# A change to a kernel

A Trainium2 kernel in raw Bass. Each change is traced through the code before it is run; then its result is given, and at the end why.

## The inputs

The reference program's inputs, by name, type and shape:

~~~text
x: float32 [32, 128, 128]
ctx_1024: float32 [32, 77, 128]
L0_xattn_Wq: float32 [128, 128]
L0_xattn_bq: float32 [128]
L0_xattn_Wk: float32 [128, 128]
L0_xattn_bk: float32 [128]
L0_xattn_Wv: float32 [128, 128]
L0_xattn_bv: float32 [128]
L0_xattn_Wo: float32 [128, 128]
L0_xattn_bo: float32 [128]
L0_ffn_Wg: float32 [8, 128]
L0_ffn_W1: float32 [8, 256, 128]
L0_ffn_b1: float32 [8, 256]
L0_ffn_W2: float32 [8, 256, 128]
L0_ffn_b2: float32 [8, 256]
L0_ffn_W3: float32 [8, 128, 256]
L0_ffn_b3: float32 [8, 128]
L1_xattn_Wq: float32 [128, 128]
L1_xattn_bq: float32 [128]
L1_xattn_Wk: float32 [128, 128]
L1_xattn_bk: float32 [128]
L1_xattn_Wv: float32 [128, 128]
L1_xattn_bv: float32 [128]
L1_xattn_Wp: float32 [128, 128]
L1_xattn_bp: float32 [128]
L1_ffn_rW: float32 [128, 8]
L1_ffn_rb: float32 [8]
L1_ffn_W1: float32 [8, 128, 512]
L1_ffn_b1: float32 [8, 512]
L1_ffn_W2: float32 [8, 512, 128]
L1_ffn_b2: float32 [8, 128]
L1_ffn_sW1: float32 [2, 128, 512]
L1_ffn_sb1: float32 [2, 512]
L1_ffn_sW2: float32 [2, 512, 128]
L1_ffn_sb2: float32 [2, 128]
~~~

## The kernel

This version passes the check below. Parts that the changes do not touch are left out, as marked.

~~~python
import numpy as np
import concourse.bass as bass
from concourse import mybir
from contextlib import ExitStack
F32 = mybir.dt.float32
F32R = mybir.dt.float32r
BF16 = mybir.dt.bfloat16
F16 = mybir.dt.float16
I32 = mybir.dt.int32
ALU = mybir.AluOpType
ACT = mybir.ActivationFunctionType
AX = mybir.AxisListType
P = 128
NT = 32
NK = 77
H = 16
DH = P // H
HG = 4
NG = H // HG
E = 8
TOPK = 2
NSH = 2
NPAIR = NT * TOPK
BLK = 256
NB = (NPAIR * P + E * (BLK - 1)) // BLK
# ... lines 26 to 34 left out
NWB = 5
NXR = 8
AHEAD = NXR - 2
NYB = 4
NQ = -(-2 * NB // NYB)
ROW = P + 2
NTOK = NT * P
PITCH = NTOK + BLK
ND = NB - TOPK * NTOK // BLK
NPAD = E + ND
GT = 4
NGRP = NT // GT
CT = GT
NCH = NT // CT
NPS = CT * TOPK
HALF = H // 2
SPAN = HALF * NK
NCK = -(-SPAN // P)
VB = 2 * 6 * 32
V_STAGE = 2 * GT * VB
KVC = P + 2 * H
NC1S = NSH * (F1 // P)
SCALE = float(1.0 / np.sqrt(np.float32(DH)))
EPS = 1e-5
BIG = 3.0e38
K_ID = 0
K_TRI = K_ID + P
K_PAIR = K_TRI + P
K_SAME = K_PAIR + P
K_BD = K_SAME + P
K_H16 = K_BD + P
K_H4 = K_H16 + H
K_REV = K_H4 + HG
K_LT = K_REV + E
K_LE = K_LT + E * E
K_TILE = K_LE + E * E
K_BASE = K_TILE + NB
K_N = K_BASE + E
D_X = GT * 6 * 32
D_N = D_X + GT * P
def constants():
    c = np.zeros((P, K_N), np.float32)
    i = np.arange(P)
    c[:, K_ID:K_TRI] = np.eye(P)
    c[:, K_TRI:K_PAIR] = i[:, None] < i[None, :]
    same = i[:, None] % E == i[None, :] % E
    c[:, K_PAIR:K_SAME] = same & (i[:, None] // E < i[None, :] // E)
    c[:, K_SAME:K_BD] = same
    c[:, K_BD:K_H16] = i[:, None] // DH == i[None, :] // DH
    c[:, K_H16:K_H4] = i[:, None] // DH == np.arange(H)
    c[:, K_H4:K_REV] = i[:, None] // DH % HG == np.arange(HG)
    e = np.arange(E)
# ... lines 87 to 93 stand in the diff
    return b % 3 + 2 * (b // 3)
def value_pieces():
    out = []
    for h in range(HALF):
        for c in range(NCK):
            f0, f1 = max(h * NK, c * P), min((h + 1) * NK, (c + 1) * P)
            if f0 < f1:
                b = 3 * (h // HG) + c - 2 * (h // HG)
                out.append((h, f0 - h * NK, f1 - h * NK, f0 - c * P, b * 32 + h % HG * DH))
    return out
NVP = len(value_pieces())
CX_FIRST, CX_MID, CX_LAST = range(2), range(2, 4), range(4, NGRP)
def spread_constants():
    c = np.zeros((P, D_N), np.float32)
    k, f = np.arange(P), np.arange(P)
    for t in range(GT):
        for b in range(6):
            for r in range(P):
                h = (P * chunk_of(b) + r) // NK
                if h // HG == b // 3:
                    at = (t * 6 + b) * 32 + t * HG + h % HG
                    c[r, [at, at + 16]] = 1.0
        src = 32 * (f // 32) + HG * t + f % 32 // DH
        c[:, D_X + t * P:D_X + (t + 1) * P] = k[:, None] == src[None, :]
    return c
def after(eng, sem, count):
    if isinstance(count, int) and count <= 0:
        return
    eng.wait_ge(sem, count)
def live(n):
    return 0 <= n < NGRP
W_K0 = 4
W_Q0 = W_K0 + P
W_HEAD = W_Q0 + P
W_V0 = W_HEAD
W_O0 = W_V0 + P
W_R0 = W_O0 + P
W_Q1 = W_R0 + E
# ... lines 132 to 136 left out
def build(nc, a, out):
    ctx = ExitStack()
    with ctx:
        sems = {}
        def S(name):
            if name not in sems:
                sems[name] = ctx.enter_context(nc.semaphore(name))
            return sems[name]
        def sb(name, shape, dt=F32):
            return ctx.enter_context(nc.sbuf_tensor(name, shape, dt))
        x_sb = sb("x_sb", [P, NT, P])
        xa = sb("xa", [P, NT, TOPK, ROW])
        ids = sb("ids", [P, NPAIR], I32)
        w_all = sb("w_all", [P, NWB * WMAX])
        w_blk = [w_all[:, i * WMAX:(i + 1) * WMAX] for i in range(NWB)]
        w_sh = sb("w_sh", [P, WSC])
        sb2 = sb("sb2", [P, 1])
        cst = sb("cst", [P, K_N])
# ... lines 155 to 161 left out
        tri = sb("tri", [P, P], BF16)
        pairm = sb("pairm", [P, P], BF16)
        same = sb("same", [P, P], BF16)
        ones_b = sb("ones_b", [P, 1], BF16)
        ones_row = sb("ones_row", [1, P])
        ident = cst[:, K_ID:K_TRI]
        kvm_all = sb("kvm_all", [P, NT * KVC])
        wide = [sb(f"wide{g}", [P, 512]) for g in range(NG)]
        smax = [sb(f"smax{i}", [P, 2 * HG]) for i in range(2)]
        sm = [sb(f"sm{i}", [P, NCK * P]) for i in range(2)]
        kf4 = sb("kf4", [P, GT * NK])
        rden = sb("rden", [P, P])
        rdx = sb("rdx", [P, GT * P])
        cxm = sb("cxm", [P, 3, GT * H])
        lent = [sb(f"lent{i}", [P, 1024])[:] for i in range(2)]
        lg = sb("lg", [P, NT, E])
        lg2 = sb("lg2", [P, CT, E])
        eqs = sb("eqs", [P, CT, E])
        top = sb("top", [P, TOPK, CT])
        first = sb("first", [P, TOPK, CT])
        high_ = [sb(f"high{i}", [P, CT], I32) for i in range(2)]
        oh = sb("oh", [P, NT, TOPK, E], BF16)
        delta = [sb(f"delta{i}", [P, CT]) for i in range(2)]
        exd = [sb(f"exd{i}", [P, CT]) for i in range(2)]
        wsum = sb("wsum", [P, CT])
        gate = [xa[:, :, c, P + 1:P + 2].rearrange("p t o -> p (t o)") for c in range(TOPK)]
        csum = sb("csum", [P, NCH, P], BF16)
        cnt = sb("cnt", [P, E])
        cnt_i = sb("cnt_i", [P, E], I32)
        til_i = sb("til_i", [P, E], I32)
        til = sb("til", [P, E])
        tmp64 = sb("tmp64", [P, 2, E, E])
        t_end = sb("t_end", [P, E])
        tail_i = sb("tail_i", [1, E], I32)
        tail = sb("tail", [1, E])
        eblk = sb("eblk", [1, NB])
        posn = sb("posn", [P, TOPK * CT, E])
        slot = sb("slot", [P, TOPK * CT])
# ... lines 200 to 207 stand in the diff
        hg = [sb(f"hg{i}", [P, NC0, BLK]) for i in range(2)]
        hT = [sb(f"hT{i}", [P, NC1, BLK]) for i in range(2)]
        ysb = [sb(f"ysb{i}", [P, 2, P]) for i in range(NYB)]
        xeT_all = sb("xeT_all", [P, NT * P])
        hS = [sb(f"hS{i}", [P, GT * P]) for i in range(4)]
        cxk = wide + hS
        yS = [sb(f"yS{i}", [P, GT * P]) for i in range(2)]
        ctx_all = xeT_all[:, 0:NT * NK]
        dcst = xeT_all[:, NT * NK:NT * NK + D_N]
        pT = [[w[:] for w in ws] for ws in (wide, hS)]
        kblk = [[b[i][:].rearrange("p c n -> p (c n)")[:, k * HG * NK:(k + 1) * HG * NK]
                 for b, k in ((hT, 0), (hT, 1), (hT, 2), (hg, 0))] for i in range(2)]
        qT4 = yS
        xn0, xnT0, oT0, xeT0 = lent[0][:, 0:512], lent[0][:, 512:1024], lent[1][:, 0:512], lent[1][:, 512:1024]
        xn4, xnT4 = (hT[0][:, 2 * i:2 * i + 2, :].rearrange("p c n -> p (c n)") for i in range(2))
        oT4 = hT[1][:, 0:2, :].rearrange("p c n -> p (c n)")
        qb4, e4, eT4, o4 = (w[:] for w in wide)
        fmax4 = sb("fmax4", [P, GT * H])
        frec4 = sb("frec4", [P, GT, 2 * H])
        bns = [sb(f"bns{w}", [P, GT, 6]) for w in range(2)]
        mv4 = [sb(f"mv4{w}", [P, GT, 2]) for w in range(2)]
        ve4 = [sb(f"ve4{w}", [P, GT]) for w in range(2)]
        rstd4 = [sb(f"rstd4{w}", [P, GT]) for w in range(2)]
        nmr4 = [sb(f"nmr4{w}", [P, GT]) for w in range(2)]
        ebase = sb("ebase", [P, GT])
        half4 = sb("half4", [P, GT])
        pairs = [ctx.enter_context(nc.psum_tensor(f"pair{i}", [P, 1024], F32)) for i in range(2)]
        high = [ctx.enter_context(nc.psum_tensor(f"bank{i}", [P, 512], F32)) for i in range(4, 8)]
        bank = [p[:, i * 512:(i + 1) * 512] for p in pairs for i in range(2)] + high
        nums = pairs[1][:].rearrange("p (t c) -> p t c", t=GT)
        xs_dram = [nc.dram_tensor(f"xs_sorted{l}", (E * PITCH + ND * BLK, ROW), F32).ap() for l in range(2)]
        y_dram = [nc.dram_tensor(f"y_tok{l}", (TOPK * NTOK + NPAD * BLK, P), F32).ap() for l in range(2)]
        block = ctx.enter_context(nc.Block())
        def vm(u, t):
            at = (GT * (u % 2) + t) * VB
            return w_all[:, at:at + VB]
        def value_stage(u):
            at = V_STAGE + u % 2 * GT * P
            return w_all[0:NK, at:at + GT * P]
# ... lines 247 to 251 left out
            return bank[6 + l]
        def chunk(w, c, n):
            return w[:, c * n:(c + 1) * n]
        @block.sync
        def _(sp):
            def inputs(t0, t1, name):
                sp.dma_start(x_sb[:, t0:t1, :], a["x"][t0:t1].rearrange("b s d -> s b d")).then_inc(S(name), 16)
            def row(i, n, name):
                sp.dma_start(bias[:, i, :], a[n].partition_broadcast(P)).then_inc(S(name), 16)
            def contexts(t0, t1, name):
                sp.dma_start(ctx_all[:, t0 * NK:t1 * NK].rearrange("d (t k) -> d t k", k=NK),
                             a["ctxT"][t0:t1].rearrange("t d k -> d t k")).then_inc(S(name), 16)
            inputs(0, GT, "x_in0")
            contexts(0, GT, "ctx_in0")
            sp.dma_start(wa[:, 0:W_HEAD], a["wa"][:, 0:W_HEAD]).then_inc(S("head_in"), 16)
            sp.dma_start(cst[:], a["cst"]).then_inc(S("cst_in"), 16)
            sp.dma_start(wa[:, W_HEAD:W_N], a["wa"][:, W_HEAD:W_N]).then_inc(S("wa_in"), 16)
            row(1, "bo0", "bias_in0")
            row(3, "bk1", "bias_in0")
            inputs(GT, 2 * GT, "x_in1")
            sp.dma_start(dcst, a["dcst"]).then_inc(S("dcst_in"), 16)
            contexts(GT, NT, "ctx_in")
            inputs(2 * GT, NT, "x_in")
            row(2, "bq1", "bias_in1")
            row(5, "bp1", "bias_in1")
            sp.dma_start(rb[:], a["rb"].partition_broadcast(P)).then_inc(S("bias_in1"), 16)
            def values(u):
                sp.wait_ge(S("v_kept"), u + 1)
                after(sp, S("pvn_done"), GT * (u - 1))
                at = GT * (u % 2) * VB
                blocks = w_all[:, at:at + GT * VB].rearrange("p (x c) -> p x c", c=VB // 2)
                stage = value_stage(u).rearrange("k (x c) -> k x c", c=P // 2)
                for h, k0, k1, r0, col in value_pieces():
                    sp.dma_start(blocks[r0:r0 + k1 - k0, :, col:col + DH], stage[k0:k1, :, h * DH:(h + 1) * DH])\
                        .then_inc(S("vm_ready"), 16)
            values(0)
            sp.dma_start(ids[:], a["ids"]).then_inc(S("ids_in"), 16)
            sp.dma_start(w_sh[:], a["ws"]).then_inc(S("ws_in"), 16)
# ... lines 290 to 296 stand in the diff
                wsrc = a[f"w{l}"]
                wc = (W0C, W1C)[l]
                def block_weights(u):
                    after(sp, S("y_sum"), u - NWB + 1)
                    b = u - l * NB
                    e = sp.value_load(e_i[0:1, 0, b:b + 1], min_val=0, max_val=E - 1)
                    sp.dma_start(w_blk[u % NWB][:, 0:wc], wsrc[bass.ds(e, 1)].rearrange("o p c -> p (o c)"))\
                        .then_inc(S(f"w_in{u % NWB}"), 16)
                def block_rows(u):
# ... lines 306 to 311 stand in the diff
                    r = sp.value_load(tail_i[0:1, k:k + 1], min_val=0, max_val=(E - 1) * PITCH + NTOK)
                    sp.dma_start(xs_dram[l][bass.ds(r, BLK), :], a["pads"][k]).then_inc(S("xs_padded"), 16)
                u0, u1 = l * NB, (l + 1) * NB
                sp.wait_ge(S("tails"), l + 1)
# ... lines 316 to 329 stand in the diff
                    if u + AHEAD < u1:
                        block_rows(u + AHEAD)
                sp.wait_ge(S("low_set"), l + 1)
                landed = [sp.value_load(low_i[0:1, k:k + 1], min_val=2 * 16, max_val=2 * 16 * NQ) for k in range(NYB)]
                for k in range(NYB):
                    sp.wait_ge(S(f"y_out{k}"), landed[k])
                results(l, 0, "low_in")
                for k in range(NYB):
                    sp.wait_ge(S(f"y_out{k}"), 2 * 16 * len(range(k, u1, NYB)))
                results(l, 1, "high_in")
            def results(l, c, name):
                for g in range(NGRP):
                    r = c * NTOK + g * GT * P
                    sp.dma_start(xa[:, GT * g:GT * (g + 1), c, 0:P],
                                 y_dram[l][r:r + GT * P, :].rearrange("(t p) d -> p t d", p=P))\
                        .then_inc(S(f"{name}{g}"), 16)
            routed(0)
            routed(1)
            for g in range(NGRP):
                sp.wait_ge(S("x_final"), g + 1)
                sp.dma_start(out[g * GT:(g + 1) * GT].rearrange("b s d -> s b d"),
                             x_sb[:, g * GT:(g + 1) * GT, :]).then_inc(S("stored"), 16)
            sp.wait_ge(S("stored"), 16 * NGRP)
        @block.gpsimd
        def _(pool):
            g = nc.gpsimd
# ... lines 356 to 361 stand in the diff
            for i in range(2):
                g.memset(kvm_all[:].rearrange("p (t c) -> p t c", t=NT)[:, i::2, P:P + 1], 1.0).then_inc(S("pool_const"), 1)
            pool.wait_ge(S("pool_const"), 8)
            links = [0]
            def link(ins):
                links[0] += 1
                ins.then_inc(S("pool_link"), 1)
                pool.wait_ge(S("pool_link"), links[0])
            def inverse_std(l, w, name, u):
                pool.wait_ge(S(f"{name}_var"), NGRP * l + u + 1)
                if name == "ln" and l == 0:
                    after(pool, S("xn_ready0"), u)
                link(g.tensor_scalar(ve4[w][:], mv4[w][:, :, 1], EPS, None, ALU.add))
                link(g.tensor_tensor(rstd4[w][:], ve4[w][:], half4[:], ALU.pow))
                link(g.tensor_tensor(nmr4[w][:], mv4[w][:, :, 0], rstd4[w][:], ALU.mult))
                g.tensor_scalar(nmr4[w][:], nmr4[w][:], -1.0, None, ALU.mult).then_inc(S(f"{name}_norm"), 1)
            def gate_exp(l, c):
                k = NCH * l + c
                pool.wait_ge(S("delta"), k + 1)
                if k == 0:
                    pool.wait_ge(S("ids_in"), 16)
                hi, ts = high_[c % 2], slice(c * CT, (c + 1) * CT)
                to = ids[:].rearrange("p (t c) -> p t c", c=TOPK)
                for i, op in ((0, ALU.add), (1, ALU.subtract)):
                    g.tensor_tensor(xa[:, ts, i, P].bitcast(I32), to[:, ts, i], hi[:], op).then_inc(S("ids_set"), 1)
                g.tensor_tensor(exd[c % 2][:], ebase[:], delta[c % 2][:], ALU.pow).then_inc(S("gexp"), 1)
            def scatter(l, c, a_, b):
                pool.wait_ge(S("slots"), NCH * l + c + 1)
                pool.wait_ge(S("ids_set"), TOPK * (NCH * l + c + 1))
                for j in range(a_, b):
                    i = NPS * c + j
                    g.indirect_dma_start(xs_dram[l], bass.IndirectOffsetOnAxis(ap=slot_i[:, i:i + 1], axis=0),
                                         xa[:, GT * c + j // TOPK, j % TOPK, :], None).then_inc(S(f"rows{l}"), 16)
            def attention0():
                def residual_bias(u):
                    pool.wait_ge(S("xn_ready0"), u + 1)
                    pool.wait_ge(S("bias0_ready"), 1)
                    xg = x_sb[:, GT * u:GT * (u + 1), :]
                    g.tensor_tensor(xg, xg, bias[:, 0, :].unsqueeze(1).to_broadcast([P, GT, P]), ALU.add)\
                        .then_inc(S("x_bias0"), 1)
                def keys(u):
                    pool.wait_ge(S("kf_ready"), u + 1)
                    after(pool, S("s_done"), 2 * GT * (u - 1))
                    for t in range(GT):
                        last = g.tensor_tensor(kblk[u % 2][t].rearrange("p (h k) -> p h k", h=HG),
                                               kf4[:, t * NK:(t + 1) * NK].unsqueeze(1).to_broadcast([P, HG, NK]),
                                               cst[:, K_H4:K_REV].unsqueeze(2).to_broadcast([P, HG, NK]), ALU.mult)
                    last.then_inc(S("kblk_ready"), 1)
                for v in range(-1, NGRP + 3):
                    if live(v - 3):
                        scatter(0, v - 3, 0, 2)
                    if live(v + 1):
                        inverse_std(0, 0, "ln", v + 1)
                    if live(v - 3):
                        scatter(0, v - 3, 2, 4)
                    if live(v - 1):
                        residual_bias(v - 1)
                    if v == -1:
                        pool.wait_ge(S("cst_in"), 16)
                    if live(v + 1):
                        keys(v + 1)
                    if v == -1:
                        g.tensor_copy(kvm_all[:].rearrange("p (t c) -> p t c", t=NT)[:, :, P + H:KVC],
                                      cst[:, K_H16:K_H4].unsqueeze(1).to_broadcast([P, NT, H])).then_inc(S("kvm_const"), 1)
                    if live(v - 3):
                        scatter(0, v - 3, 4, 6)
                        if v == NGRP:
                            scatter(0, v - 3, 6, NPS)
                    if live(v - 2):
                        gate_exp(0, v - 2)
                    if live(v - 3) and v != NGRP:
                        scatter(0, v - 3, 6, NPS)
                    if live(v - 1):
                        inverse_std(0, 1, "lne", v - 1)
            def attention1():
                for u in range(-2, NGRP + 2):
                    if live(u + 1):
                        inverse_std(1, 0, "ln", u + 1)
                    if live(u - 2):
                        scatter(1, u - 2, 3, NPS)
                    if live(u - 1):
                        gate_exp(1, u - 1)
                        scatter(1, u - 1, 0, 3)
                    if live(u):
                        inverse_std(1, 1, "lne", u)
            def results(l):
                for u in range(l * NB, (l + 1) * NB):
                    pool.wait_ge(S("y_ready"), u + 1)
                    for t in range(2):
# ... lines 451 to 459 stand in the diff
            s_ = nc.scalar
            act.wait_ge(S("pool_const"), 8)
            act.wait_ge(S("head_in"), 16)
            def copy_out(dst, src):
                return s_.activation(dst, src, ACT.Copy)
            def normed(w, t, dst, src):
                return s_.activation(dst, src, ACT.Identity, bias=nmr4[w][:, t:t + 1], scale=rstd4[w][:, t:t + 1])
            def keep_input(l, u):
                act.wait_ge(S("lne_norm"), NGRP * l + u + 1)
                for t in range(GT):
                    last = normed(1, t, xa[:, GT * u + t, :, 0:P],
                                  x_sb[:, GT * u + t, :].unsqueeze(1).to_broadcast([P, TOPK, P]))
                last.then_inc(S(f"xe_ready{l}"), 1)
            def norm_input(l, u, dst):
                act.wait_ge(S("ln_norm"), NGRP * l + u + 1)
                for t in range(GT):
                    last = normed(0, t, dst[:, t * P:(t + 1) * P], x_sb[:, GT * u + t, :])
                last.then_inc(S(f"xn_ready{l}"), 1)
            def context_values(g):
                act.wait_ge(S("cx_vals"), g + 1)
                copy_out(kvm(g)[0:NK, :, 0:P], bank[2 + g % 2][0:NK, :].rearrange("k (t d) -> k t d", t=GT))\
                    .then_inc(S("cx_v"), 1)
            def context_exp(g):
                act.wait_ge(S("cx_sub"), g + 1)
                s_.activation(cxk[g][0:NK, :], cxk[g][0:NK, :], ACT.Exp).then_inc(S("cx_exp"), 1)
            def attention0():
                def exps(T, gs):
                    for gr in gs:
                        G = NG * T + gr
                        act.wait_ge(S("t_done"), G + 1)
                        after(act, S("pvd_done"), T - 1)
                        after(act, S("pvn_done"), T - 1)
                        n = unit_columns(gr)
                        s_.activation(pT[T % 2][gr][:, 0:n], bank[2 + gr % 2][:, 0:n], ACT.Exp, scale=SCALE)\
                            .then_inc(S("exp_done"), 1)
                def kept_turned(u):
                    act.wait_ge(S("xeT_done0"), u + 1)
                    copy_out(xeT0, bank[6][:]).then_inc(S("xeT_ready0"), 1)
# ... lines 498 to 517 left out
                for T in range(-GT, NT + 2 * GT):
# ... lines 519 to 521 left out
                    if T == NT + 1:
# ... lines 523 to 546 left out
            def routed(l):
                nc_ = (NC0, NC1)[l]
                bcol = (B0, B1)[l]
                def up(u):
                    k, w = u % 2, w_blk[u % NWB]
                    for c in range(nc_):
                        src = chunk(bank[2 * k + c // 2], c % 2, BLK)
# ... lines 554 to 562 left out
                for u in range(l * NB, (l + 1) * NB):
# ... lines 564 to 613 left out
        def _(dve):
            v = nc.vector
            links = [0]
            def link(ins):
                links[0] += 1
                ins.then_inc(S("route"), 1)
                dve.wait_ge(S("route"), links[0])
            def choose(l, c, k):
                ts = slice(c * CT, (c + 1) * CT)
                def over_e(ap):
                    return ap.unsqueeze(2).to_broadcast([P, CT, E])
                rev = cst[:, K_REV:K_LT].unsqueeze(1).to_broadcast([P, CT, E])
# ... lines 626 to 628 left out
                else:
                    src = lg2[:]
                    link(v.scalar_tensor_tensor(src, oh[:, ts, 0, :], -BIG, lg[:, ts, :], ALU.mult, ALU.add))
                link(v.reduce_max(top[:, k, :], src, AX.X))
                link(v.tensor_tensor(eqs[:], src, over_e(top[:, k, :]), ALU.is_equal))
                link(v.tensor_tensor(eqs[:], eqs[:], rev, ALU.mult))
                link(v.reduce_max(first[:, k, :], eqs[:], AX.X))
                link(v.tensor_tensor(oh[:, ts, k, :], rev, over_e(first[:, k, :]), ALU.is_equal))
                if k == 1:
                    after(dve, S("gexp"), NCH * l + c - 1)
                    link(v.tensor_tensor(delta[c % 2][:], top[:, 1, :], top[:, 0, :], ALU.subtract))
                    link(v.tensor_tensor(top[:, 0, :], first[:, 0, :], first[:, 1, :], ALU.is_lt))
                    v.tensor_scalar(high_[c % 2][:], top[:, 0, :], float(NTOK), None, ALU.mult).then_inc(S("delta"), 1)
            def sums(l, c):
                n = NPS * E
                dve.wait_ge(S("colsum"), NCH * l + c + 1)
                v.tensor_copy(csum[0:n, c, :], rank_bank(l)[0:n, 0:1].to_broadcast([n, P])).then_inc(S("csum"), 1)
            def slots(l, c):
                ct = CT
                n = NPS
                ts = slice(c * ct, (c + 1) * ct)
                ex = exd[c % 2][:, 0:ct]
                after(dve, S("slots"), NCH * l + c)
                dve.wait_ge(S("gexp"), NCH * l + c + 1)
                link(v.tensor_scalar(wsum[:, 0:ct], ex, 1.0, None, ALU.add))
                link(v.reciprocal(gate[0][:, ts], wsum[:, 0:ct]))
                link(v.tensor_tensor(gate[1][:, ts], ex, gate[0][:, ts], ALU.mult))
                dve.wait_ge(S("ranks"), NCH * l + c + 1)
                link(v.tensor_tensor(posn[:, 0:n, :], rank_bank(l)[:, 0:n * E].rearrange("p (c e) -> p c e", e=E),
                                     cst[:, K_BASE:K_N].unsqueeze(1).to_broadcast([P, n, E]), ALU.add))
                link(v.tensor_tensor(posn[:, 0:n, :], posn[:, 0:n, :], oh[:, ts, :, :].rearrange("p t c e -> p (t c) e"),
                                     ALU.mult))
                link(v.reduce_sum(slot[:, 0:n], posn[:, 0:n, :], AX.X))
                v.tensor_copy(slot_i[:, c * n:(c + 1) * n], slot[:, 0:n]).then_inc(S("slots"), 1)
            def region_tails(l):
                dve.wait_ge(S("counts"), l + 1)
                link(v.tensor_tensor(tail[:], bank[4 - l][0:1, 0:E], cst[0:1, K_BASE:K_N], ALU.add))
                v.tensor_copy(tail_i[:], tail[:]).then_inc(S("tails"), 1)
            def block_list(l):
                link(v.tensor_scalar(cnt[:], bank[4 - l][:, 0:E], float(BLK - 1), None, ALU.add))
                link(v.tensor_copy(cnt_i[:], cnt[:]))
                link(v.tensor_single_scalar(til_i[:], cnt_i[:], 8, ALU.arith_shift_right))
                link(v.tensor_copy(til[:], til_i[:]))
                tb = til[:].unsqueeze(1).to_broadcast([P, E, E])
# ... lines 673 to 689 stand in the diff
                low = eacc[:, 0:NYB]
# ... lines 691 to 697 stand in the diff
                v.tensor_copy(low_i[:], low).then_inc(S("low_set"), 1)
            def routed(l):
                bcol = B0 + NC0
                ycol = (B0 + 2 * NC0, B1 + NC1)[l]
                def copy_x(u):
                    dve.wait_ge(S("xT_done"), u + 1)
                    after(dve, S("up_done"), 2 * (u - 1))
                    v.tensor_copy(xT[u % 2][:], bank[6][:, 0:BLK]).then_inc(S("xT_ready"), 1)
                def gated(u):
                    k, w = u % 2, w_blk[u % NWB]
                    for c in range(NC0):
                        dve.wait_ge(S("silu_done"), NC0 * u + c + 1)
                        dve.wait_ge(S("up_done"), 2 * u + 2)
                        after(dve, S("down_done"), u - 1)
                        v.scalar_tensor_tensor(hT[k][:, c, :], chunk(bank[2 * k + 1], c, BLK),
                                               w[:, bcol + c:bcol + c + 1], hg[k][:, c, :], ALU.add, ALU.mult)\
                            .then_inc(S("h_ready"), 1)
                def outputs(u):
                    y = ysb[u % NYB]
                    dve.wait_ge(S("down_done"), u + 1)
                    after(dve, S(f"y_out{u % NYB}"), 2 * 16 * (u // NYB))
                    v.tensor_tensor(y[:], bank[4 + u % 2][:, 0:BLK].rearrange("p (t d) -> p t d", t=2),
                                    w_blk[u % NWB][:, ycol:ycol + P].unsqueeze(1).to_broadcast([P, 2, P]), ALU.add)\
                        .then_inc(S("y_sum"), 1)
                    dve.wait_ge(S("y_sum"), u + 1)
                    v.tensor_tensor(y[:], y[:], xr[u % NXR][:, :, P + 1:P + 2].to_broadcast([P, 2, P]), ALU.mult)\
                        .then_inc(S("y_ready"), 1)
                u0, u1 = l * NB, (l + 1) * NB
                copy_x(u0)
                for u in range(u0, u1 + 2):
                    if u + 1 < u1:
                        copy_x(u + 1)
                    if u >= u0 + 2:
                        outputs(u - 2)
                    if u < u1 and l == 0:
                        gated(u)
                    if l == 0 and u < 3 * NGRP:
                        context_soft(*divmod(u, 3))
            def shared_add(g):
                dve.wait_ge(S("sT_done"), g + 1)
                xg = x_sb[:, GT * g:GT * (g + 1), :].rearrange("p t d -> p (t d)")
                v.tensor_tensor(xg, xg, bank[7][:], ALU.add).then_inc(S("sx_added"), 1)
            def combine(l, g, c, done):
                dve.wait_ge(S(("low_in", "high_in")[c] + str(g)), 16 * (l + 1))
                xg = x_sb[:, GT * g:GT * (g + 1), :]
                v.tensor_tensor(xg, xg, xa[:, GT * g:GT * (g + 1), c, 0:P], ALU.add).then_inc(S(done), 1)
# ... lines 744 to 754 left out
            def context_shift(g):
# ... lines 756 to 758 left out
                link(v.reduce_max(cxm[0:NK, 0, :], k, AX.X))
                v.tensor_tensor(heads(cxk[g][0:NK, :]), k, cxm[0:NK, 0, :].unsqueeze(2).to_broadcast([NK, GT * H, DH]),
                                ALU.subtract).then_inc(S("cx_sub"), 1)
            def context_soft(g, step):
                cx = heads(cxk[g][0:NK, :])
                if step == 0:
                    dve.wait_ge(S("cx_exp"), g + 1)
                    after(dve, S("cx_soft"), g)
                    link(v.reduce_sum(cxm[0:NK, 1, :], cx, AX.X))
                if step == 1:
                    link(v.reciprocal(cxm[0:NK, 2, :], cxm[0:NK, 1, :]))
                if step == 2:
                    v.tensor_tensor(cx, cx, cxm[0:NK, 2, :].unsqueeze(2).to_broadcast([NK, GT * H, DH]), ALU.mult)\
                        .then_inc(S("cx_soft"), 1)
            def context_kept(g):
# ... lines 774 to 777 left out
                v.tensor_tensor(kv[:, :, :, 0:P], got[:, :, :, 0:P],
                                cst[:, K_BD:K_H16].unsqueeze(1).unsqueeze(1).to_broadcast([P, 2, 2, P]), ALU.mult)
                v.tensor_tensor(kv[:, :, :, P:P + H],
                                cst[:, K_H16:K_H4].unsqueeze(1).unsqueeze(1).to_broadcast([P, 2, 2, H]),
                                got[:, :, :, P:P + 1].to_broadcast([P, 2, 2, H]), ALU.mult).then_inc(S("kvm_ready"), 1)
            def attention0():
# ... lines 784 to 786 left out
                def score_max(T, ab):
                    dve.wait_ge(S("s_done"), 2 * T + ab + 1)
                    link(v.reduce_max(smax[ab][:].rearrange("q (b h) -> q b h", b=2), score(ab), AX.X))
                def score_sub(T, ab):
                    after(dve, S("t_done"), NG * (T - 1) + 2 * ab + 2)
                    v.tensor_tensor(sm[ab][:, 0:SPAN].rearrange("q (b h k) -> q b h k", b=2, k=NK), score(ab),
                                    smax[ab][:].rearrange("q (b h) -> q b h", b=2).unsqueeze(3)
                                    .to_broadcast([P, 2, HG, NK]), ALU.subtract).then_inc(S("s_sub"), 1)
                def tiles(u):
# ... lines 796 to 804 left out
                def output(u):
                    dve.wait_ge(S("rdx_ready"), u + 1)
                    dve.wait_ge(S("pvn_done"), GT * (u + 1))
                    v.tensor_tensor(oT0, bank[4][:], rdx[:], ALU.mult).then_inc(S("o_ready0"), 1)
                def residual(u):
                    dve.wait_ge(S("proj_done0"), u + 1)
                    dve.wait_ge(S("x_bias0"), u + 1)
                    v.tensor_tensor(tiles(u), tiles(u), bank[6][:].rearrange("p (t d) -> p t d", t=GT), ALU.add)\
# ... lines 813 to 841 left out
                v.tensor_copy(tri[:], cst[:, K_TRI:K_PAIR]).then_inc(S("dve_const"), 1)
                v.tensor_copy(pairm[:], cst[:, K_PAIR:K_SAME]).then_inc(S("dve_const"), 1)
                v.tensor_copy(same[:], cst[:, K_SAME:K_BD]).then_inc(S("dve_const"), 1)
                dve.wait_ge(S("head_in"), 16)
                v.tensor_copy(rden[:], qk_col[:, 2:3].to_broadcast([P, P])).then_inc(S("bv_wide"), 1)
                dve.wait_ge(S("kvm_const"), 1)
                for T in range(-GT, NT + 2 * GT):
# ... lines 849 to 857 left out
                    if T == NT:
                        for g in CX_FIRST:
                            context_shift(g)
                    if T == NT + GT:
                        for g in CX_MID:
                            context_shift(g)
                        v.tensor_copy(rden[:], qk_col[:, 3:4].to_broadcast([P, P])).then_inc(S("bv_wide"), 1)
                    if T == -2:
                        dve.wait_ge(S("bv_done"), 1)
                        dve.wait_ge(S("bias_in0"), 32)
                        v.tensor_tensor(bias[:, 0, :], bank[6][:, 0:P], bias[:, 1, :], ALU.add)\
# ... lines 869 to 876 left out
                v.tensor_tensor(bias[:, 5, :], bank[7][:, 0:P], bias[:, 5, :], ALU.add).then_inc(S("bias1_ready"), 1)
# ... lines 878 to 883 left out
            link(v.tensor_tensor(sb2[:], w_sh[:, sbc:sbc + 1], w_sh[:, sbc + 1:sbc + 2], ALU.add))
            v.tensor_scalar(sb2[:], sb2[:], 1.0 / NSH, None, ALU.mult).then_inc(S("sb2_ready"), 1)
            def attention1():
                def over_d(ap):
                    return ap.unsqueeze(2).to_broadcast([P, GT * H, DH])
                def tiles(u):
# ... lines 890 to 894 left out
                def with_bias(u):
                    dve.wait_ge(S("xn_ready1"), u + 1)
                    v.tensor_tensor(tiles(u), tiles(u), bias[:, 5, :].unsqueeze(1).to_broadcast([P, GT, P]), ALU.add)\
                        .then_inc(S("x_bias1"), 1)
                def query(u):
                    dve.wait_ge(S("q1_done"), u + 1)
                    link(v.tensor_tensor(qb4.rearrange("p (t d) -> p t d", t=GT),
                                         bank[1][:].rearrange("p (t d) -> p t d", t=GT),
                                         bias[:, 2, :].unsqueeze(1).to_broadcast([P, GT, P]), ALU.add))
                    link(v.reduce_max(fmax4[:], heads(qb4), AX.X))
                    v.tensor_tensor(heads(qb4), heads(qb4), over_d(fmax4[:]), ALU.subtract).then_inc(S("f_sub"), 1)
                def logits(u):
                    dve.wait_ge(S("logit_done1"), u + 1)
                    link(v.tensor_tensor(lg[:, GT * u:GT * (u + 1), :],
                                         bank[1][:, 0:GT * E].rearrange("p (t e) -> p t e", e=E),
                                         rb[:].unsqueeze(1).to_broadcast([P, GT, E]), ALU.add))
                def output(u):
                    def by_tile(ap):
                        return ap.rearrange("p (t h d) -> p t h d", t=GT, d=DH)
                    def over(a, b):
                        return frec4[:, :, a:b].unsqueeze(3).to_broadcast([P, GT, H, DH])
                    dve.wait_ge(S("num_done1"), u + 1)
                    link(v.reciprocal(frec4[:], nums[:, :, P:KVC]))
                    v.tensor_tensor(by_tile(o4), nums[:, :, 0:P].rearrange("p t (h d) -> p t h d", d=DH), over(0, H),
                                    ALU.mult)
                    link(v.tensor_tensor(by_tile(e4), by_tile(e4), over(H, 2 * H), ALU.mult))
                    v.tensor_tensor(o4, o4, e4, ALU.add).then_inc(S("o_ready1"), 1)
                def residual(u):
                    dve.wait_ge(S("proj_done1"), u + 1)
                    dve.wait_ge(S("x_bias1"), u + 1)
                    v.tensor_tensor(tiles(u), tiles(u), bank[1][:].rearrange("p (t d) -> p t d", t=GT), ALU.add)\
# ... lines 926 to 965 left out
        def _(pe):
# ... lines 967 to 991 left out
            def context_values(g):
                after(pe, S("cx_v"), g - 1)
                for t in range(GT):
                    at = (GT * g + t) * NK
                    last = one(bank[2 + g % 2][0:NK, t * P:(t + 1) * P], ctx_all[:, at:at + NK], wv1)
                last.then_inc(S("cx_vals"), 1)
            def context_keys(g):
                after(pe, S("cx_sub"), g - 1)
                mm(bank[g % 2][0:NK, :], ones_row[:, 0:NK], bias[0:1, 3, :].unsqueeze(1).to_broadcast([1, GT, P]),
                   start=True, stop=False)
                for t in range(GT):
                    at = (GT * g + t) * NK
                    last = mm(bank[g % 2][0:NK, t * P:(t + 1) * P], ctx_all[:, at:at + NK], wk1,
                              start=False, stop=(t == GT - 1))
                last.then_inc(S("cx_keys"), 1)
            def context_product(g):
                pe.wait_ge(S("cx_soft"), g + 1)
                after(pe, S("kvm_ready"), g - 1)
                for t in range(GT):
                    at = t // 2 * 512 + t % 2 * (P + 1)
                    last = one(pairs[g % 2][:, at:at + P + 1], cxk[g][0:NK, t * P:(t + 1) * P],
                               kvm(g)[0:NK, t, 0:P + 1])
                last.then_inc(S("kvp_done"), 1)
            def attention0():
# ... lines 1016 to 1042 left out
                def weighted(T):
# ... lines 1044 to 1048 left out
                    for i in range(3):
                        for gr in range(NG):
                            r = slice(32 * gr, 32 * gr + 32)
                            at = (gr * 3 + i) * 32
                            last = mm(tile(bank[4], t)[r, :], vm(u, t)[:, at:at + 32], weights_of(T, gr, i),
                                      start=(i == 0), stop=(i == 2))
                    last.then_inc(S("pvn_done"), 1)
                def summed(T):
# ... lines 1057 to 1062 left out
                    for i in range(3):
                        for gr in range(NG):
                            r = slice(32 * gr, 32 * gr + 32)
                            at = (t * 6 + gr % 2 * 3 + i) * 32
                            last = mm(bank[5][r, 0:P], dcst[:, at:at + 32], weights_of(T, gr, i),
# ... lines 1068 to 1093 left out
                def values(u):
# ... lines 1095 to 1097 left out
                    for t in range(GT):
                        at = (GT * u + t) * NK
                        last = one(tile(bank[7], t)[0:NK, :], ctx_all[:, at:at + NK], wv0)
# ... lines 1101 to 1115 left out
                for T in range(-GT, NT + 2 * GT):
# ... lines 1117 to 1130 left out
                    if 0 < T <= NT and s > 1:
                        weighted(T - 1)
                    if 0 < T <= NT and s == 0:
                        summed(T - 1)
                    if 0 <= T + 1 < NT:
# ... lines 1136 to 1138 left out
                    if 0 < T <= NT and s <= 1:
                        weighted(T - 1)
                    if 0 < T <= NT and s > 0:
                        summed(T - 1)
                    if T == NT:
                        pe.wait_ge(S("s_sub"), 2 * NT)
# ... lines 1145 to 1149 left out
                    if T == NT:
                        for g in CX_FIRST:
                            context_values(g)
                    if T == NT + GT:
# ... lines 1154 to 1167 left out
                    if T == NT + GT - 1:
# ... lines 1169 to 1177 left out
            def routed(l):
                nc_ = (NC0, NC1)[l]
                nu = UP // P
                u0, u1 = l * NB, (l + 1) * NB
                def h_count(u):
                    return NC0 * NB * l + nc_ * (u - u0)
# ... lines 1184 to 1189 left out
                def up(u):
                    k, w = u % 2, w_blk[u % NWB]
                    pe.wait_ge(S("xT_ready"), u + 1)
                    pe.wait_ge(S(f"w_in{u % NWB}"), 16 * (u // NWB + 1))
                    after(pe, S("h_ready"), h_count(max(u - 1, u0)))
                    for c in range(nu):
                        last = one(chunk(bank[2 * k + c // 2], c % 2, BLK), chunk(w, c, P), xT[k][:])
                        if c % 2 == 1:
                            last.then_inc(S("up_done"), 1)
                def down(u):
                    k, w = u % 2, w_blk[u % NWB]
# ... lines 1201 to 1207 left out
                turn_x(u0)
                for u in range(u0, u1 + 1):
# ... lines 1210 to 1213 left out
                    if u > u0:
# ... lines 1215 to 1220 left out
            pe.wait_ge(S("h_ready"), NC0 * NB)
# ... lines 1222 to 1335 left out
def kernel(**inputs):
    import concourse.bacc as _bacc
    from concourse.bass_utils import run_bass_kernel_spmd as _run
    i = {k: np.asarray(v) for k, v in inputs.items()}
# ... lines 1340 to 1342 left out
    def rows(v):
        return np.broadcast_to(v[:, None, :], (E, P, P))
# ... lines 1345 to 1347 left out
    w0 = np.concatenate([i[M0 + "W1"].transpose(0, 2, 1), i[M0 + "W2"].transpose(0, 2, 1),
                         halves(i[M0 + "W3"].transpose(0, 2, 1)),
                         cols(i[M0 + "b1"]), cols(i[M0 + "b2"]), rows(i[M0 + "b3"])], axis=2)
    w1 = np.concatenate([i[M1 + "W1"], halves(i[M1 + "W2"]), cols(i[M1 + "b1"]), rows(i[M1 + "b2"])], axis=2)
    ws = np.concatenate([np.concatenate([i[M1 + "sW1"][s], halves(i[M1 + "sW2"])[s]], axis=1) for s in range(NSH)]
                        + [cols(i[M1 + "sb1"])[s] for s in range(NSH)]
                        + [cols(i[M1 + "sb2"])[s] for s in range(NSH)], axis=1)
    wa = np.concatenate([i[n][:, None] for n in (A0 + "bq", A0 + "bk", A0 + "bv", A1 + "bv")]
                        + [i[A0 + "Wk"].T, i[A0 + "Wq"].T, i[A0 + "Wv"].T, i[A0 + "Wo"].T, i[M0 + "Wg"].T]
                        + [i[A1 + "Wq"].T, i[A1 + "Wk"].T, i[A1 + "Wv"].T, i[A1 + "Wp"].T, i[M1 + "rW"]], axis=1)
    pp, tt, cc = np.ogrid[:P, :NT, :TOPK]
    ids = (cc * NTOK + tt * P + pp).reshape(P, -1).astype(np.int32)
    pads = np.zeros((NPAD, BLK, ROW), np.float32)
    pads[:, :, P] = (TOPK * NTOK + np.arange(NPAD * BLK, dtype=np.int32).reshape(NPAD, BLK)).view(np.float32)
    arrays = {
        "x": i["x"], "ids": ids, "pads": pads, "ctxT": i["ctx_1024"].transpose(0, 2, 1), "cst": constants(), "dcst": spread_constants(), "w0": w0, "w1": w1,
# ... lines 1364 to 1366 left out
    arrays = {"in_" + k: np.ascontiguousarray(v) for k, v in arrays.items()}
# ... lines 1368 to 1370 left out
    out = nc.dram_tensor("out", (NT, P, P), F32, kind="ExternalOutput").ap()
# ... lines 1372 to 1374 left out
~~~

## The check

Each version is built for the chip and then run in the instruction-level simulator with its race detector on. The run must end, and the outputs must be finite and agree with the reference within bounds. A version can fail by a data race, a semaphore race, a deadlock, NaN or inf, wrong values, a read of memory that it has not written, or a refusal by the build. The simulator fills memory that was never written with NaN and refuses most reads of bytes that still belong to an earlier tile.

## Change 1, to the kernel above

~~~diff
--- before.py
+++ after.py
@@ -87,7 +87,7 @@
     c[:, K_REV:K_LT] = E - e
     c[:, K_LT:K_LE] = (e[None, :] < e[:, None]).reshape(-1)
     c[:, K_LE:K_TILE] = (e[None, :] <= e[:, None]).reshape(-1)
-    c[:, K_TILE:K_BASE] = np.arange(NB)
+    c[:, K_TILE:K_BASE] = np.arange(NB) - NB
     c[:, K_BASE:] = PITCH * e
     return c
 def chunk_of(b):
@@ -200,8 +200,11 @@
         slot_i = sb("slot_i", [P, NPAIR], I32)
         ecmp = sb("ecmp", [1, NB, E])
         eacc = sb("eacc", [1, NB])
-        e_i = sb("e_i", [1, 2, NB], I32)
-        erow = sb("erow", [1, 2, NB])
+        e_i = sb("e_i", [1, 3, NB], I32)
+        erow = sb("erow", [1, 3, NB])
+        tiles = sb("tiles", [1, NB])
+        pad_b = sb("pad_b", [1, NB])
+        mark = sb("mark", [1, 1])
         low_i = sb("low_i", [1, NYB], I32)
         xr = [sb(f"xr{i}", [P, 2, ROW]) for i in range(NXR)]
         xT = [sb(f"xT{i}", [P, BLK]) for i in range(2)]
@@ -290,7 +293,7 @@
             for l in range(2):
                 for k in range(ND):
                     r = E * PITCH + k * BLK
-                    sp.dma_start(xs_dram[l][r:r + BLK, :], a["pads"][E + k]).then_inc(S("xs_padded"), 16)
+                    sp.dma_start(xs_dram[l][r:r + BLK, :], a["pads"][E + k]).then_inc(S("blocks_padded"), 16)
             for u in range(1, NGRP):
                 values(u)
             def routed(l):
@@ -306,6 +309,11 @@
                     after(sp, S(f"y_out{u % NYB}"), 2 * 16 * ((u - NXR) // NYB + 1))
                     b = u - l * NB
                     r = sp.value_load(e_i[0:1, 1, b:b + 1], min_val=0, max_val=E * PITCH + (ND - 1) * BLK)
+                    if b < ND:
+                        count = sp.value_load(e_i[0:1, 2, b:b + 1], min_val=1, max_val=3)
+                        sp.wait_ge(S("sorted"), count)
+                    if b == ND:
+                        sp.wait_ge(S("sorted"), l + 2)
                     sp.dma_start(xr[u % NXR][:], xs_dram[l][bass.ds(r, BLK), :].rearrange("(p t) d -> p t d", t=2))\
                         .then_inc(S(f"xr_in{u % NXR}"), 16)
                 def tail_rows(k):
@@ -316,14 +324,12 @@
                 for k in range(E):
                     tail_rows(k)
                 sp.wait_ge(S("emap"), l + 1)
-                for u in range(u0, u0 + 2):
-                    block_weights(u)
-                sp.wait_ge(S(f"rows{l}"), TOPK * 16 * NT)
-                sp.wait_ge(S("xs_padded"), 16 * (2 * ND + (l + 1) * E))
+                sp.wait_ge(S("blocks_padded"), 16 * 2 * ND)
+                sp.wait_ge(S("xs_padded"), 16 * (l + 1) * E)
                 for k in range(AHEAD):
+                    if k < NWB:
+                        block_weights(u0 + k)
                     block_rows(u0 + k)
-                    if 2 <= k + 1 < NWB:
-                        block_weights(u0 + k + 1)
                 for u in range(u0, u1):
                     if u + NWB < u1:
                         block_weights(u + NWB)
@@ -356,6 +362,7 @@
             g.memset(half4[:], -0.5).then_inc(S("pool_const"), 1)
             g.memset(ebase[:], float(np.exp(1.0))).then_inc(S("pool_const"), 1)
             g.memset(ones_row[:], 1.0).then_inc(S("pool_const"), 1)
+            g.memset(mark[:], 0.0).then_inc(S("sorted"), 1)
             g.memset(w_all[:, 0:2 * GT * VB], 0.0).then_inc(S("pool_const"), 1)
             for i in range(2):
                 g.memset(sm[i][:, SPAN:NCK * P], 0.0).then_inc(S("pool_const"), 1)
@@ -451,9 +458,14 @@
                         g.indirect_dma_start(y_dram[l], bass.IndirectOffsetOnAxis(
                             ap=xr[u % NXR][:, t, P:P + 1].bitcast(I32), axis=0), ysb[u % NYB][:, t, :], None)\
                             .then_inc(S(f"y_out{u % NYB}"), 16)
+            def rows_sorted(l):
+                pool.wait_ge(S(f"rows{l}"), TOPK * 16 * NT)
+                g.memset(mark[:], 0.0).then_inc(S("sorted"), 1)
             attention0()
+            rows_sorted(0)
             results(0)
             attention1()
+            rows_sorted(1)
             results(1)
         @block.scalar
         def _(act):
@@ -673,17 +685,21 @@
                 link(v.tensor_tensor(tmp64[:, 0], tb, cst[:, K_LE:K_LE + E * E].rearrange("p (a b) -> p a b", a=E),
                                      ALU.mult))
                 link(v.reduce_sum(t_end[:], tmp64[:, 0], AX.X))
-                tiles = cst[0:1, K_TILE:K_TILE + NB]
+                link(v.tensor_tensor(tiles[:], cst[0:1, K_TILE:K_TILE + NB], t_end[0:1, E - 1:E].to_broadcast([1, NB]),
+                                     ALU.add))
                 link(v.tensor_tensor(ecmp[:], t_end[0:1, :].unsqueeze(1).to_broadcast([1, NB, E]),
-                                     tiles.unsqueeze(2).to_broadcast([1, NB, E]), ALU.is_le))
-                link(v.reduce_sum(eacc[:], ecmp[:], AX.X))
+                                     tiles[:].unsqueeze(2).to_broadcast([1, NB, E]), ALU.is_le))
+                link(v.reduce_sum(erow[:, 0, :], ecmp[:], AX.X))
                 link(v.tensor_tensor(ecmp[:], ecmp[:], til[0:1, :].unsqueeze(1).to_broadcast([1, NB, E]), ALU.mult))
                 link(v.reduce_sum(eblk[:], ecmp[:], AX.X))
-                link(v.tensor_tensor(eblk[:], tiles, eblk[:], ALU.subtract))
+                link(v.tensor_tensor(eblk[:], tiles[:], eblk[:], ALU.subtract))
                 link(v.tensor_scalar(eblk[:], eblk[:], float(BLK), None, ALU.mult))
-                link(v.tensor_scalar(erow[:, 1, :], eacc[:], float(PITCH), None, ALU.mult))
+                link(v.tensor_scalar(pad_b[:], tiles[:], 0.0, None, ALU.is_lt))
+                link(v.tensor_scalar(erow[:, 1, :], erow[:, 0, :], float(PITCH), None, ALU.mult))
                 link(v.tensor_tensor(erow[:, 1, :], erow[:, 1, :], eblk[:], ALU.add))
-                link(v.tensor_scalar(erow[:, 0, :], eacc[:], float(E - 1), None, ALU.min))
+                link(v.scalar_tensor_tensor(erow[:, 1, :], pad_b[:], float(E * PITCH + ND * BLK), erow[:, 1, :],
+                                            ALU.mult, ALU.add))
+                link(v.tensor_scalar(erow[:, 2, :], pad_b[:], -1.0, float(l + 2), ALU.mult, ALU.add))
                 v.tensor_copy(e_i[:], erow[:]).then_inc(S("emap"), 1)
                 at = l * NB
                 below = ecmp[:].rearrange("p b e -> p (b e)")[:, 0:NYB * NQ]
@@ -691,7 +707,7 @@
                 link(v.memset(below, 0.0))
                 if l == 1:
                     link(v.memset(below[:, 0:NB], 1.0))
-                link(v.tensor_tensor(below[:, at:at + NB], tiles, t_end[0:1, E - 2:E - 1].to_broadcast([1, NB]),
+                link(v.tensor_tensor(below[:, at:at + NB], tiles[:], t_end[0:1, E - 2:E - 1].to_broadcast([1, NB]),
                                      ALU.is_lt))
                 link(v.reduce_sum(low, below.rearrange("p (j k) -> p k j", k=NYB), AX.X))
                 link(v.tensor_scalar(low, low, float(2 * 16), None, ALU.mult))
~~~

### Trace

1. The diff in order.
- K_TILE holds b-NB instead of b.
- e_i and erow gain a third row; new tiles, pad_b [1,NB] and mark [1,1].
- Dummy-block pads count on "blocks_padded".
- block_rows gains a register wait on "sorted" for b < ND and a fixed wait at b == ND.
- The SP preamble drops the rows{l} wait, splits the xs_padded wait and interleaves weights with rows.
- Pool adds a memset of mark at the start and rows_sorted(l) before each results(l).
- block_list computes shifted tile numbers, pad flags, rows and wait counts; below reads tiles[:].

2. Constants. NPAIR = 64, so NB = (8192+2040)//256 = 39. ND = 39-32 = 7, NPAD = 15, PITCH = 4352, E*PITCH = 34816. The number T of real blocks lies between 32 and 39.

3. Block numbers. tiles[b] = b-39+T. With T = 35: b=0 gives -4, b=3 gives -1, b=4 gives 0, b=38 gives 34. Does a negative tile select a wrong expert? `is_le` of t_end >= 0 against a negative gives 0, so the expert is 0 and the start is 0. Real tiles stay below t_end[7], so the expert is at most 7 without the removed min. Both fit the value_load bounds.

4. Rows. A pad gives tiles*256 + 34816 + 1792. For T=35, b=0: 34816+768, dummy 3; b=3: 34816+1536, dummy 6. For T=32 the dummies are 0 to 6, b=6 being the last. For T=39 there are none. The maximum is E*PITCH+(ND-1)*BLK, exactly max_val. All values are exact in fp32. A real block gets expert*PITCH + (tile-start)*256, as the two ecmp sums provide.

5. Wait counts. erow row 2 is -pad + (l+2): pad 1, real 2 in layer 0; pad 2, real 3 in layer 1. Pool increments "sorted" with the initial mark memset (1), rows_sorted(0) (2) and rows_sorted(1) (3). Values fit 1..3. Can a real block be read early? For b<7 its own count is l+2; at b=7 the fixed wait is l+2 and later blocks follow it on SP. That closes it.

6. Does "sorted" cover the scatters? Pool waits rows{l} >= 2*16*32 = 1024, which is 64 scatters times 16, the full count. The memset follows that wait, and its increment fires on completion. SP therefore inherits the ordering. The later result DMAs into xa, which the scatters read, come after b == 7 and stay covered.

7. Is mark written twice without order? The first memset precedes those counted in `pool.wait_ge(S("pool_const"), 8)`, and all writes are on partition 0, served by one Q7 core. The Trainium skill states a core starts N+1 after finishing its share of N. Between the later two lie many link waits. Closed.

8. Pads. blocks_padded reaches 2*7*16 = 224, and SP waits `16 * 2 * ND` = 224. xs_padded is 8*16 = 128 for layer 0 and 256 after layer 1. Both are totals of everything issued so far, so no partial sum can satisfy them. Does a pad read overlap a scatter? Dummy rows start at 34816; tokens and tails end at 7*4352+4352 = 34816 at most. Disjoint.

9. Weights. The old order loaded u0,u0+1, then 2,3,4; the new loop has k=0..4 before rows, k=5 only rows. w_all also holds vm and value_stage. Can blocks 2 to 4 overwrite them early? emap follows the counts of all logits, and output(u) waits `pvn_done` for every tile. Layer 1 waits y_sum 35 to 39 for u=39..43. Closed.

10. Deadlock. SP stops at the first real block, at b=7 at the latest, until the last scatter. Pool needs DVE slots, and no printed line ties slots to routed blocks. Layer 0's b=7 has no y_out wait; b=8 waits y_out0 >= 32, and results(0) follows rows_sorted(0), so it can be met. Layer 1: u=39 waits y_out3 >= 32*8, layer 0 work. No cycle.

11. Low half. below stays a prefix of ones: pads (negative < t_end[6]) then real tiles below t_end[6]. Since y_out counts every block in order, pads must be counted, and they are. 4096 low rows give at least 16 blocks, so every k has at least 4; max is 640. outputs(u) waits for block u-4, so the threshold is exact.

12. PSUM. The removed rows wait formerly also held xr_in, and thus the PE transpose into bank[6] (copy_x reads it), behind all DVE slots. `return bank[6 + l]` appears to be the rank bank, read by slots(0, 7). A pad block can now land before the scatters end. Can PE write bank[6] while slots(0,7) reads it? xr_in still follows emap, so if DVE runs slots before block_list(0), emap closes it. The call order (869-883), PE's lead-in and turn_x (1184-1189) are left out, so this stays open. In layer 1 the rank bank is 7, which the transpose does not touch; counts in bank 3 are read before emap.

13. Operands. tiles, pad_b and erow are fp32 in SBUF on VectorE, each written with a link before use. e_i copies three rows, all written. e_i's layer 1 rewrite comes after SP's layer 0 loads through low_in. Local functions tiles(u) live inside attention0/1 and do not shadow block_list's name. Growth is about 630 bytes per partition.

14. Weighing. Indexing, counts, pads and low thresholds hold. The riskiest new access is the early pad block entering bank[6]; the emap wait closes it provided that the last slots come first on DVE. No printed line shows a failure, so a pass is the forecast, with a bank 6 data race as the main alternative.

Verdict before the run: it passes the check (chance of passing: 69 in 100).

### Result

The version passed the check.

## Why change 1 passed

A near version failed with a semaphore race:

~~~text
SemaphoreRace: SP (I-13699) waits for semaphore $123 rows0 >= 16, which can be met by Pool (I-3133) (incremented it to 16) and also by Pool (I-3538) (incremented it to 1024): on hardware the wait may pass after either.
~~~

From that version to this one:

~~~diff
--- before.py
+++ after.py
@@ -205,4 +205,5 @@
         tiles = sb("tiles", [1, NB])
         pad_b = sb("pad_b", [1, NB])
+        mark = sb("mark", [1, 1])
         low_i = sb("low_i", [1, NYB], I32)
         xr = [sb(f"xr{i}", [P, 2, ROW]) for i in range(NXR)]
@@ -310,8 +311,8 @@
                     r = sp.value_load(e_i[0:1, 1, b:b + 1], min_val=0, max_val=E * PITCH + (ND - 1) * BLK)
                     if b < ND:
-                        landed = sp.value_load(e_i[0:1, 2, b:b + 1], min_val=16, max_val=TOPK * 16 * NT)
-                        sp.wait_ge(S(f"rows{l}"), landed)
+                        count = sp.value_load(e_i[0:1, 2, b:b + 1], min_val=1, max_val=3)
+                        sp.wait_ge(S("sorted"), count)
                     if b == ND:
-                        sp.wait_ge(S(f"rows{l}"), TOPK * 16 * NT)
+                        sp.wait_ge(S("sorted"), l + 2)
                     sp.dma_start(xr[u % NXR][:], xs_dram[l][bass.ds(r, BLK), :].rearrange("(p t) d -> p t d", t=2))\
                         .then_inc(S(f"xr_in{u % NXR}"), 16)
@@ -362,4 +363,5 @@
             g.memset(ebase[:], float(np.exp(1.0))).then_inc(S("pool_const"), 1)
             g.memset(ones_row[:], 1.0).then_inc(S("pool_const"), 1)
+            g.memset(mark[:], 0.0).then_inc(S("sorted"), 1)
             g.memset(w_all[:, 0:2 * GT * VB], 0.0).then_inc(S("pool_const"), 1)
             for i in range(2):
@@ -457,7 +459,12 @@
                             ap=xr[u % NXR][:, t, P:P + 1].bitcast(I32), axis=0), ysb[u % NYB][:, t, :], None)\
                             .then_inc(S(f"y_out{u % NYB}"), 16)
+            def rows_sorted(l):
+                pool.wait_ge(S(f"rows{l}"), TOPK * 16 * NT)
+                g.memset(mark[:], 0.0).then_inc(S("sorted"), 1)
             attention0()
+            rows_sorted(0)
             results(0)
             attention1()
+            rows_sorted(1)
             results(1)
         @block.scalar
@@ -693,6 +700,5 @@
                 link(v.scalar_tensor_tensor(erow[:, 1, :], pad_b[:], float(E * PITCH + ND * BLK), erow[:, 1, :],
                                             ALU.mult, ALU.add))
-                link(v.tensor_scalar(erow[:, 2, :], pad_b[:], float(16 - TOPK * 16 * NT), float(TOPK * 16 * NT),
-                                     ALU.mult, ALU.add))
+                link(v.tensor_scalar(erow[:, 2, :], pad_b[:], -1.0, float(l + 2), ALU.mult, ALU.add))
                 v.tensor_copy(e_i[:], erow[:]).then_inc(S("emap"), 1)
                 at = l * NB
~~~

The weak point is the register-held wait that lets a pad block through before the scatters end. In the near version a pad block waited on `rows{l}` with `landed` down to 16. Pool adds to that semaphore with 64 scatter DMAs of 16 each, up to 1024, and several are in flight together. The message says `rows0 >= 16` can be met by I-3133 and also by I-3538: the wait names no one DMA. The Trainium skill (DMA page) agrees that completion is not FIFO and that an intermediate count does not tell which bytes landed.

Here `rows{l}` is waited on only by Pool, for the full `TOPK * 16 * NT`, which needs all 64. Blocks wait on `sorted`, raised only by three `g.memset(mark[:], 0.0)` on the one Pool queue, with `pool.wait_ge(S(f"rows{l}"), TOPK * 16 * NT)` before the second and third. So 1, 2 and 3 each have one source. `float(l + 2)` less the pad flag asks 1 or 2 in layer 0 and 2 or 3 in layer 1. A real block, and every block from b == 7 on, still waits for all scatters. The rule is the message's, supported by the skill page. Whether the near version would read wrong rows on a chip is not run; its pad blocks read rows that no scatter writes.

The trace in hindsight. The forecast was right. Steps 5 and 6 decided it: the counts 1 to 3, and the full 1024 before each later memset. They did not ask whether each later increment of `sorted` is ordered after the wait or after the increments it counts, which is what the near version got wrong for `rows0`; step 7 only ordered the memsets as writes. False in step 7: "The first memset precedes those counted"; three of the eight counted memsets (half4, ebase, ones_row) stand before it and five after. Step 9 (emap after the logits) and step 12 (slots before block_list) rested on left-out lines. The pass settles step 12's bank[6] doubt and step 10's deadlock doubt for the simulated run only.

To carry over. When a change waits on a semaphore shared by many DMAs in flight, check that every increment the value does not count is ordered after the wait or after the increments it counts; the full sum of all issued by then, with later ones ordered so, meets this. For an intermediate stage, a separate semaphore whose increments are ordered one after another on one queue, as `sorted` is here, meets it too.
